# A change to a kernel

A Trainium2 kernel in raw Bass. Each change is traced through the code before it is run; then its result is given, and at the end why.

## The inputs

From the reference program:

~~~python
kernel_name = 'mk_perceiver_d1_seqx_r4_20a85d'
~~~

The reference program's inputs, by name, type and shape:

~~~text
x: float32 [8, 64, 256]
ctx_768: float32 [8, 1601, 192]
mask_BxS2_bk0: bool [8, 1601]
L0_xattn_ln_x_g: float32 [192]
L0_xattn_ln_x_b: float32 [192]
L0_xattn_ln_l_g: float32 [256]
L0_xattn_ln_l_b: float32 [256]
L0_xattn_qn_g: float32 [64]
L0_xattn_kn_g: float32 [64]
L0_xattn_Wq: float32 [256, 256]
L0_xattn_Wkv: float32 [512, 192]
L0_xattn_Wlkv: float32 [512, 256]
L0_xattn_Wo: float32 [256, 256]
L0_xattn_bo: float32 [256]
L0_attn_mu0: float32 [256]
L0_attn_W_x0: float32 [160, 256]
L0_attn_W_x2: float32 [256, 160]
L0_attn_x_bias: float32 [5, 256]
L0_attn_W_r: float32 [128, 256]
L0_attn_W_w1: float32 [64, 256]
L0_attn_W_w2: float32 [128, 64]
L0_attn_b_w2: float32 [128]
L0_attn_W_k: float32 [128, 256]
L0_attn_W_v: float32 [256, 256]
L0_attn_W_g: float32 [256, 256]
L0_attn_bonus: float32 [4, 32]
L0_attn_gn_weight: float32 [256]
L0_attn_gn_bias: float32 [256]
L0_attn_W_o: float32 [256, 256]
L0_ffn_gate_w: float32 [16, 256]
L0_ffn_e_bias: float32 [16]
L0_ffn_gate_proj: float32 [16, 128, 256]
L0_ffn_up_proj: float32 [16, 128, 256]
L0_ffn_down_proj: float32 [16, 256, 128]
L0_ffn_shared_gate_w: float32 [128, 256]
L0_ffn_shared_up_w: float32 [128, 256]
L0_ffn_shared_down_w: float32 [256, 128]
~~~

## The kernel

This version passes the check below. Parts that the changes do not touch are left out, as marked.

~~~python
from contextlib import ExitStack
import numpy as np
import concourse.bass as bass
from concourse import mybir
F32 = mybir.dt.float32
F32R = mybir.dt.float32r
BF16 = mybir.dt.bfloat16
U8 = mybir.dt.uint8
I32 = mybir.dt.int32
ALU = mybir.AluOpType
ACT = mybir.ActivationFunctionType
AX = mybir.AxisListType
P = 128
B, T, D = 8, 64, 256
S, DC = 1601, 192
H, DH = 4, 64
NT = B * T // P
# ... lines 18 to 22 left out
ROW = DC + 1
# ... lines 24 to 27 left out
NG = (FULL + 1) // 2 + 1
NPAIR = H // 2
NE, INTER, TOPK, TOPG, NGRP = 16, 128, 4, 2, 4
# ... lines 31 to 36 left out
def constants():
    i = np.arange(P)
    same = i[:, None] // T == i[None, :] // T
# ... lines 40 to 42 left out
    for lv in range(LEVELS):
# ... lines 44 to 47 left out
        pick[:, lv] = (u // T == queries // T) & (u // (2 * m) == queries // (2 * m)) & ((u // m) % 2 == 0)
# ... lines 49 to 55 left out
def build(nc, a, out):
    x_dram = a["x"].rearrange("b t d -> (b t) d").rearrange("(i p) d -> p i d", p=P)
    out_dram = out.rearrange("b t d -> (b t) d").rearrange("(i p) d -> p i d", p=P)
    with ExitStack() as ctx:
        def sb(name, shape, dt=F32):
            return ctx.enter_context(nc.sbuf_tensor(name, shape, dt))
        def sem(name):
            return ctx.enter_context(nc.semaphore(name))
        bank = ctx.enter_context(nc.psum_tensor("bank", [P, 8, 512], F32))
        ps = [bank[:, i, :] for i in range(8)]
# ... lines 66 to 80 left out
        ident = sb("ident", [P, P])
# ... lines 82 to 86 left out
        split_b = sb("split_b", [P, 6, B * T], F32R)
# ... lines 88 to 95 left out
        ones = sb("ones", [P, P])
        ones_row = ones[0:1, :]
# ... lines 98 to 106 left out
        qkg = sb("qkg", [P, 1])
        wo = sb("wo", [P, 2, D])
        bo = sb("bo", [1, D])
        wx0 = sb("wx0", [P, 2, 160])
# ... lines 111 to 128 left out
        xT = sb("xT", [P, 2, B * T])
        qkss = sb("qkss", [P, 2 * NT * H])
        qkr = sb("qkr", [P, 2 * NT * H])
        oT = sb("oT", [P, NPAIR, B * T])
# ... lines 133 to 141 left out
        vlat, qb, part_max, at = carve(at, (P, NT, D), (P, B * NPAIR, P), (P, 2, D))
        wkv_raw, wq, wlkv, qk, _ = carve(at_temp, (P, 2, 2 * D), (P, 2, D), (P, 2, 2 * D), (P, 2, NT, D))
        klT = big[:].rearrange("p i d -> p (i d)").rearrange("p (a k) -> p a k", a=NPAIR)
        wkT = sb("wkT", [P, NPAIR, 194])
# ... lines 146 to 156 left out
        qmax = sb("qmax", [P, NPAIR])
        lsum = sb("lsum", [P, NPAIR])
        rl = sb("rl", [P, NPAIR])
        side = sb("side", [P, 1922])
        ysb, olat, yT, diag, mbc, row_max_part, _ = carve(0, (P, NPAIR, ROW), (P, NPAIR, P), (P, 2, NPAIR, P), (P, NPAIR, P), (P, D), (P, D), of=side)
        wt, xpb, fe, _ = carve(0, (65, B * T), (32, B * T), (P, 12, NT, NE), of=side)
        experts, at = carve(0, (P, NE + 1, 3 * 2 * INTER))
        ed = experts[:, :, 4 * INTER:]
        delta, at = carve(at, (P, 2, B * T))
        at_mixed = at
        *mixed, at_tmix = carve(at, *[(P, 2, B * T)] * 5)
        aT, _ = carve(at_mixed, (P, NT, H, P))
        sil0, sil1, inter0, inter1, at_pw = carve(at_mixed, *[(P, B * T)] * 4)
        sil, inter = [sil0, sil1], [inter0, inter1]
        *tmix, at = carve(at_tmix, *[(P, B * T)] * 2)
        on, _ = carve(at_tmix - 2 * 2 * B * T, (P, NT, D))
        rblk1, _ = carve(at_tmix, (P, H, NT, P // 2))
        xpa, rT, rkT, ew, vn, sgT, ex, ruk, rblk0, at = carve(
            at, (P, B * T), (P, B * T), (P, B * T), (P, NT, 128), (P, NT, D), (P, 2, B * T), (P, LEVELS, B * T), (P, B * T), (P, H, NT, P // 2))
# ... lines 176 to 184 left out
        x_in = sem("x_in"); lat_in = sem("lat_in"); setup_in = sem("setup_in"); mixer_in = sem("mixer_in"); expert_in = sem("expert_in")
        ctx_in = [[sem(f"ctx_in{i}_{k}") for k in range(2)] for i in range(4)]; ctxT_in = [sem(f"ctxT_in{i}") for i in range(2)]; sd_in = [sem(f"sd_in{i}") for i in range(2)]
        mask_in_sem = sem("mask_in_sem"); stored = sem("stored")
        pool_const = sem("pool_const"); ones_ready = sem("ones_ready"); mask_ready = sem("mask_ready")
        ln_stats = sem("ln_stats"); ln_aggr = sem("ln_aggr"); ln_rstd = sem("ln_rstd"); ln_out = sem("ln_out")
        tok_T = sem("tok_T"); tok_T_evac = sem("tok_T_evac")
        wkv_scaled = sem("wkv_scaled"); wkv_sums = sem("wkv_sums"); wkv_ready = sem("wkv_ready"); keyq_const = sem("keyq_const"); qkg_ready = sem("qkg_ready"); wk_split = sem("wk_split")
# ... lines 192 to 198 stand in the diff
        sdT_mm = sem("sdT_mm"); sdT_evac = sem("sdT_evac")
        sd_rest = sem("sd_rest"); xs_split = sem("xs_split"); xs_rest = sem("xs_rest"); xs_early = sem("xs_early"); xs_small = sem("xs_small"); xs_side = sem("xs_side"); side_in = [sem(f"side_in{i}") for i in range(3)]
        k_mm = sem("k_mm"); k_sq = sem("k_sq"); k_ss = sem("k_ss"); k_r = sem("k_r"); s_norm = sem("s_norm"); s_max = sem("s_max")
        ls_mm = sem("ls_mm"); ls_evac = sem("ls_evac")
        max_ready = sem("max_ready"); maxT_mm = sem("maxT_mm"); max_diag = sem("max_diag"); mbc_mm = sem("mbc_mm"); mbc_evac = sem("mbc_evac")
        shifted = sem("shifted"); exp_done = sem("exp_done")
        y_part = sem("y_part"); y_mm = sem("y_mm"); y_evac = sem("y_evac"); olat_mm = sem("olat_mm"); olat_evac = sem("olat_evac")
        yT_mm = sem("yT_mm"); yT_evac = sem("yT_evac"); o_mm = sem("o_mm"); o_evac = sem("o_evac")
        res_mm = sem("res_mm"); res_add = sem("res_add")
        d_ready = sem("d_ready"); xx_ready = sem("xx_ready"); xp_mm = sem("xp_mm"); xp_act = sem("xp_act")
        wx2_zero = sem("wx2_zero"); wx2_in = sem("wx2_in"); mu_mm = sem("mu_mm"); mu_use = sem("mu_use"); mixed_even = sem("mixed_even"); mixed_odd = sem("mixed_odd")
        r_mm = sem("r_mm"); r_evac = sem("r_evac"); kk_mm = sem("kk_mm"); kk_evac = sem("kk_evac")
        w1_mm = sem("w1_mm"); w1_act = sem("w1_act"); w2_mm = sem("w2_mm"); w2_act = sem("w2_act")
        v_mm = sem("v_mm"); v_evac = sem("v_evac"); g_mm = sem("g_mm"); g_act = sem("g_act")
        e_mm = sem("e_mm"); e_act = sem("e_act"); ruk_ready = sem("ruk_ready"); dc_mm = sem("dc_mm")
        wv_centred = sem("wv_centred"); r_block = sem("r_block"); dc_evac = sem("dc_evac"); vd_ready = sem("vd_ready"); a_zero = sem("a_zero"); left_ready = sem("left_ready"); right_ready = sem("right_ready"); a_mm = sem("a_mm"); a_pick = sem("a_pick")
        av_mm = sem("av_mm"); o_sq = sem("o_sq")
        gn_var = sem("gn_var"); gn_r = sem("gn_r"); o_gated = sem("o_gated"); oT2_mm = sem("oT2_mm"); oT2_evac = sem("oT2_evac"); oT2_ready = sem("oT2_ready")
        gu_high = sem("gu_high"); gu_low = sem("gu_low"); ed_high = sem("ed_high"); ed_low = sem("ed_low")
        x_high = sem("x_high"); x_low = sem("x_low"); inter_high = sem("inter_high"); inter_low = sem("inter_low")
        gate_mm = sem("gate_mm"); gate_exp = sem("gate_exp"); comb_ready = sem("comb_ready")
        gu_mm = sem("gu_mm"); silu = sem("silu"); inter_ready = sem("inter_ready"); down_mm = sem("down_mm"); acc_done = sem("acc_done")
        pool_tick = sem("pool_tick"); vec_tick = sem("vec_tick")
# ... lines 222 to 234 left out
        groups = B * NG
        LEAD = NG + 5
        SHIFT = NG + 2
        SUM = NG + 4
        steps = groups + 2 * NG
        def lat_rows(b):
            return slice(T * (b % 2), T * (b % 2) + T)
# ... lines 242 to 256 left out
        def _(sp):
# ... lines 258 to 284 left out
            for dst, src in ((ident[:], a["c_ident"]), (cols[:], a["v_cols"]), (lnx[:], a["v_lnx"])):
# ... lines 286 to 295 left out
            mixer_weights = (
# ... lines 297 to 299 left out
                    (wx0[:], a["t_W_x0"].rearrange("(c p) n -> p c n", p=P)),
# ... lines 301 to 319 left out
            for u in range(groups):
                b, g = divmod(u, NG)
                if u + 2 < groups:
                    move_side(u + 2)
                if g == 0 and b + 2 < B:
                    if b + 2 >= 4:
                        sp.wait_ge(y_part, NG * (b - 2) + 3)
                    else:
                        sp.wait_ge(fold_mm, 4)
                        sp.wait_ge(lat_nT, 4)
# ... lines 330 to 339 left out
                if 2 * NG <= u < 2 * NG + len(mixer_weights):
                    dst, src = mixer_weights[u - 2 * NG]
                    sp.dma_start(dst, src).then_inc(mixer_in, 16)
# ... lines 343 to 346 left out
            wait_lows(sp, groups - 1)
            sp.wait_ge(xs_side, groups)
            sp.wait_ge(y_mm, B - 2)
            sp.wait_ge(k_ss, groups)
# ... lines 351 to 358 left out
        MIXER = 18 * 16
        EXPERT = 3 * 16
        @block.gpsimd
        def _(pool):
# ... lines 363 to 368 left out
            pool.memset(ones[:], 1.0).then_inc(ones_ready, 1)
# ... lines 370 to 375 left out
            pool.memset(qb[:], 0.0).then_inc(pool_const, 1)
# ... lines 377 to 382 left out
            def context_scales(b):
# ... lines 384 to 389 left out
                pool.tensor_tensor(csd[:], cve[:, k], crs[:, k], ALU.mult).then_inc(ctx_ready, 2)
            def mask_bias():
                pool.wait_ge(mask_in_sem, 16)
                pool.tensor_scalar(mask_flat[:], mask_in[:], 1.0, -MASKED, ALU.subtract, ALU.mult).then_inc(mask_ready, 1)
            def latent_rms(half):
                pool.wait_ge(lat_ss, 4 * (half + 1))
                of_half = lambda v: v[:].rearrange("p (j x) -> p j x", j=2)[:, :, 2 * H * half:2 * H * (half + 1)]
                then(pool.tensor_scalar(of_half(qkr), of_half(qkss), 1.0 / DH, 1e-16, ALU.mult, ALU.max))
# ... lines 398 to 416 left out
            def rstd_twice():
# ... lines 418 to 421 left out
                then(pool.tensor_tensor(w, v, v, ALU.mult))
                then(pool.tensor_tensor(w, w, mv[:, :, 1], ALU.mult))
                then(pool.tensor_scalar(w, w, LN_EPS, None, ALU.add))
                then(pool.tensor_tensor(w, w, neg_half[:, 0:NT], ALU.pow))
                pool.tensor_tensor(rs[:], v, w, ALU.mult).then_inc(ln_rstd, 1)
# ... lines 427 to 435 left out
            for u in range(groups):
                b, g = divmod(u, NG)
                if u + 2 < groups:
# ... lines 439 to 444 left out
                if u == 0:
                    pool.wait_ge(fold_mm, 4)
                    pool.wait_ge(vlat_mm, 2)
                    pool.wait_ge(lat_nT, 4)
# ... lines 449 to 457 left out
            for k, i in enumerate(ORDER):
                pool.wait_ge(mu_use, 2 * k + 2)
                pool.tensor_tensor(mixed[i][:, 1, :], tmix[1][:], xT[:, 1, :], ALU.add).then_inc(mixed_odd, 1)
# ... lines 461 to 468 left out
            pool.tensor_tensor(vd.rearrange("p i (h d) -> p (i h) d", h=H), vn.rearrange("p i (h d) -> p (i h) d", h=H),
                               dcoef[:].rearrange("p i h -> p (i h)").unsqueeze(2).broadcast_to([P, NT * H, DH]), ALU.mult).then_inc(vd_ready, 1)
# ... lines 471 to 476 left out
            for h in range(2):
                pool.wait_ge(gn_var, h + 1)
                part = slice(2 * H * h, 2 * H * (h + 1))
                then(pool.tensor_scalar(hs[:, 2, part], hs[:, 1, part], 1.0 / DH, LN_EPS, ALU.mult, ALU.add))
# ... lines 481 to 492 left out
        def _(pe):
            def mm(out_, l, r, start=True, stop=True, shared=False):
                return nc.tensor.matmul(out_, l, r, start=start, stop=stop, skip_group_check=shared)
            def keep_warm(to, n):
                for _ in range(n):
                    mm(to[:, 0:2 * P], ident[:], wo[:, 0, :])
            LATENT_BANK = (2, 3, 6, 7)
            def weight_sums():
                pe.wait_ge(pool_const, 1)
                pe.wait_ge(wkv_scaled, 1)
                for c in range(2):
                    mm(ps[4][:], ones[0:CH[c], :], wkv[0:CH[c], c, :], c == 0, c == 1)
# ... lines 505 to 507 left out
            def turn_latents():
                pe.wait_ge(ln_out, NT)
                for i in range(NT):
                    for c in range(2):
                        last = nc.tensor.transpose(ps[c][:, i * P:(i + 1) * P], big[:, i, c * P:(c + 1) * P], ident[:])
                last.then_inc(tok_T, 1)
            def latent_queries(i):
                pe.wait_ge(tok_T_evac, 2)
                pe.wait_ge(lat_in, LATENT)
                to = ps[LATENT_BANK[i]]
                for c in range(2):
                    mm(to[:, 0:D], xT[:, c, i * P:(i + 1) * P], wq[:, c, :], c == 0, c == 1)
                for c in range(2):
                    last = mm(to[:, D:2 * D], xT[:, c, i * P:(i + 1) * P], wlkv[:, c, 0:D], c == 0, c == 1)
                last.then_inc(lat_mm, 1)
            def latent_values(k):
                for i in (2 * k, 2 * k + 1):
                    for c in range(2):
# ... lines 526 to 537 stand in the diff
                    for c in range(2):
                        last = nc.tensor.transpose(ps[4][:, pair * 194 + c * P:pair * 194 + c * P + TWIN[c]],
                                                   wkv[0:TWIN[c], c, pair * P:(pair + 1) * P], ident[0:TWIN[c], 0:TWIN[c]])
                last.then_inc(wkT_mm, 1)
            def turn_sd(b):
                pe.wait_ge(ctx_ready, 2 * (b + 1))
                if b == 1:
                    pe.wait_ge(ls_evac, 1)
                elif b:
                    pe.wait_ge(mbc_evac, b - 1)
                to = misc if b else ps[5]
                nc.tensor.transpose(to[0:FULL + 1, 0:P], csd[:], ident[:]).then_inc(sdT_mm, 1)
            def fold_queries():
                pe.wait_ge(wkT_evac, 1)
# ... lines 552 to 557 stand in the diff
                if b == 4:
                    pe.wait_ge(sdT_evac, 3)
                else:
                    pe.wait_ge(o_evac, 2 * (b - 4))
                for c in range(2):
                    for pair in range(NPAIR):
                        last = mm(misc[0:TWIN[c], (2 * c + pair) * P:(2 * c + pair + 1) * P], wkT[:, pair, c * P:c * P + TWIN[c]], qb[:, b * NPAIR + pair, :])
# ... lines 565 to 590 left out
            def latent_scores(b):
                if b == 0:
                    pe.wait_ge(lat_kT_evac, 1)
                for pair in range(NPAIR):
                    last = mm(spare_bank(b)[lat_rows(b), pair * P:(pair + 1) * P], klT[:, pair, b * T:(b + 1) * T], qb[:, b * NPAIR + pair, :])
                last.then_inc(ls_mm, 1)
            def turn_max(b):
# ... lines 598 to 606 left out
                for pair in range(NPAIR):
                    last = nc.tensor.transpose(misc[:, pair * P:(pair + 1) * P], row_max_part[:, pair * P:(pair + 1) * P], ident[:])
                last.then_inc(maxT_mm, 1)
            def spread_max(b):
                pe.wait_ge(max_diag, b + 1)
                mm(misc[:, 0:D], ones[:], diag[:].rearrange("p j k -> p (j k)")).then_inc(mbc_mm, 1)
            def context_sum(m):
# ... lines 614 to 617 left out
                for t in tiles(g):
                    r = rows(t)
                    for pair in range(NPAIR):
                        last = mm(y_bank[:, pair * D:pair * D + ROW], sn[b % 2][0:r, t, pair * P:(pair + 1) * P], xh[b % 4][0:r, t, :],
                           t == 0 and pair == 0, False, shared=True)
                last.then_inc(y_part, 1)
                if g == NG - 1:
                    for pair in range(NPAIR):
                        last = mm(y_bank[:, pair * D + ROW:pair * D + ROW + 1], lat_tile(b)[:, pair * P:(pair + 1) * P], ones[lat_rows(b), 0:1],
                                  False, pair == NPAIR - 1, shared=True)
                    last.then_inc(y_mm, 1)
            def latent_out(b):
# ... lines 630 to 635 left out
                for pair in range(NPAIR):
                    last = mm(misc[:, pair * P:(pair + 1) * P], lat_tile(b)[:, pair * P:(pair + 1) * P], vlat[lat_rows(b), b // 2, pair * P:(pair + 1) * P])
                last.then_inc(olat_mm, 1)
            def turn_sum(b):
# ... lines 640 to 643 left out
                for c in range(2):
                    for pair in range(NPAIR):
                        last = nc.tensor.transpose(misc[0:HEIGHT[c], (2 * c + pair) * P:(2 * c + pair + 1) * P], ysb[:, pair, c * P:c * P + HEIGHT[c]], ident[:])
                last.then_inc(yT_mm, 1)
            def head_out(b):
                pe.wait_ge(yT_evac, 2 * (b + 1))
                for pair in range(NPAIR):
                    to = misc[:, pair * P:(pair + 1) * P]
                    v = slice(D + pair * P, D + (pair + 1) * P)
                    mm(to, wkv[:, 0, v], yT[:, 0, pair, :], True, False)
                    mm(to, wkv[0:HEIGHT[1], 1, v], yT[0:HEIGHT[1], 1, pair, :], False, False)
                    last = mm(to, olat[:, pair, :], ident[:], False, True)
                last.then_inc(o_mm, 1)
            def project(i, to):
                pe.wait_ge(o_evac, 4 * (i + 1) if i else 8)
                if i == 0:
                    pe.wait_ge(mixer_in, MIXER)
                for c in range(NPAIR):
                    mm(to, oT[:, c, i * P:(i + 1) * P], wo[:, c, :], c == 0, False)
                last = mm(to, ones_row, bo[:], False, True)
                if i % 2:
                    last.then_inc(res_mm, 1)
            def turn_tokens(k, to):
                pe.wait_ge(ln_out, normed(1 + k))
                for i in (2 * (k % 2), 2 * (k % 2) + 1):
# ... lines 669 to 682 stand in the diff
            weight_sums()
            turn_latents()
            for i in range(NT):
                latent_queries(i)
            turn_key_weights()
            latent_values(0)
            latent_values(1)
            turn_sd(0)
            turn_queries()
            fold_queries()
            for u in range(steps):
                b, g = divmod(u, NG)
                if u < groups:
                    keys(u)
                if g == 0 and b < B:
                    latent_scores(b)
                if g == 0 and 2 <= b <= 5:
                    refold_queries(b + 2)
                if g == 0 and b == 6:
                    project(0, misc[:, 0:D])
# ... lines 703 to 716 stand in the diff
                    spread_max(b - 1)
                if g == 3 and 2 <= b <= B + 1:
                    latent_out(b - 2)
                if g == 4 and b == 7:
# ... lines 721 to 731 stand in the diff
                for c in range(2):
                    s = 2 * k + c
                    if s >= 4:
                        pe.wait_ge(mu_use, s - 3)
                    if i < 4:
                        mm(ps[s % 4][:], wx2a[:, i, c * P:(c + 1) * P], xpa[:]).then_inc(mu_mm, 1)
# ... lines 738 to 746 left out
            for c in range(2):
                last = mm(ps[5][0:64, :], ww1[:, c, :], mixed[1][:, c, :], c == 0, c == 1)
# ... lines 749 to 751 left out
            for c in range(2):
                last = mm(ps[4][:], wr[:, c, :], mixed[0][:, c, :], c == 0, c == 1)
# ... lines 754 to 760 left out
            for c in range(2):
                last = mm(ps[6][:], wk[:, c, :], mixed[2][:, c, :], c == 0, c == 1)
# ... lines 763 to 779 left out
            def values(k):
                wait_mixed(3)
                pe.wait_ge(wv_centred, 1)
                for i in (2 * k, 2 * k + 1):
                    for c in range(2):
                        last = mm(ps[k][:, (i % 2) * D:(i % 2 + 1) * D], mixed[3][:, c, i * P:(i + 1) * P], wv[:, c, :], c == 0, c == 1)
                last.then_inc(v_mm, 1)
            def gates(k):
# ... lines 788 to 790 left out
                for c in range(2):
                    last = mm(ps[2 + k][:], wg[:, c, k * P:(k + 1) * P], mixed[4][:, c, :], c == 0, c == 1)
# ... lines 793 to 811 left out
            def own_values(half):
                pe.wait_ge(vd_ready, 1)
                pe.wait_ge(a_pick, LEVELS - 1)
                for i in (2 * half, 2 * half + 1):
                    mm(ps[4 + half][:, (i % 2) * D:(i % 2 + 1) * D], ident[:], vd[:, i, :], i % 2 == 0, False, shared=True)
            def weigh(half):
                pe.wait_ge(a_pick, LEVELS)
                for i in (2 * half, 2 * half + 1):
                    for h in range(H):
                        last = mm(ps[4 + half][:, (i % 2) * D + h * DH:(i % 2) * D + (h + 1) * DH], aT[:, i, h, :], vn[:, i, h * DH:(h + 1) * DH],
                                  False, i % 2 == 1 and h == H - 1, shared=True)
                last.then_inc(av_mm, 1)
            def turn_gated(half):
                pe.wait_ge(o_gated, half + 1)
                for i in (2 * half, 2 * half + 1):
                    for c in range(2):
                        last = nc.tensor.transpose(ps[6 + half][:, c * 2 * P + (i % 2) * P:c * 2 * P + (i % 2 + 1) * P], on[:, i, c * P:(c + 1) * P], ident[:])
# ... lines 829 to 847 left out
            keep_warm(ps[0], 5)
# ... lines 849 to 852 left out
            keep_warm(ps[0], 5)
# ... lines 854 to 863 left out
            keep_warm(ps[7], 2)
            PASSES = ((0, 0), (1, 0), (0, 1))
            def gate_up(e, half):
# ... lines 867 to 870 left out
                part = slice(half * 2 * P, (half + 1) * 2 * P)
                for j in range(2):
                    for s, (x_, w_) in enumerate(PASSES):
                        for c in range(2):
                            last = mm(ps[2 * e + j][:, part], gu_part[e][w_][:, j, c * INTER:(c + 1) * INTER], x_part[x_][:, c, part], s == 0 and c == 0, s == 2 and c == 1)
                    if half:
                        last.then_inc(gu_mm, 1)
            gate_up(0, 0)
            turn_tokens(3, ps[5])
            gate_up(1, 0)
# ... lines 881 to 886 stand in the diff
                for i in range(NT):
                    if e >= 2 and i % 2 == 0:
                        pe.wait_ge(acc_done, (e - 2) * NT + i + 2)
                    for s, (x_, w_) in enumerate(PASSES):
                        last = mm(ps[4 + 2 * (e % 2) + i // 2][:, (i % 2) * D:(i % 2 + 1) * D], inter_part[x_][:, i * P:(i + 1) * P], down_part[e % 2][w_], s == 0, s == 2)
                    if i % 2:
# ... lines 893 to 905 left out
        def _(act):
            A = nc.scalar.activation
            def evac_latents():
                act.wait_ge(setup_in, SETUP)
                act.wait_ge(tok_T, 1)
                for c in range(2):
                    A(xT[:, c, :], ps[c][:], ACT.Identity, bias=lnl_b[:, c:c + 1], scale=lnl_g[:, c:c + 1]).then_inc(tok_T_evac, 1)
            def square_latents(i):
                act.wait_ge(lat_mm, i + 1)
                A(kn_sq(i), ps[(2, 3, 6, 7)[i]][:], ACT.Square).then_inc(lat_sq, 1)
            def evac_values(k):
                act.wait_ge(vlat_mm, k + 1)
# ... lines 918 to 929 stand in the diff
                act.wait_ge(fold_mm, j + 1)
                A(keyq[0:TWIN[c], 2 * c, 1:5, pair * P:(pair + 1) * P], ps[FOLD_BANK[j]][0:TWIN[c], :].rearrange("p (b q) -> p b q", b=4), ACT.Copy).then_inc(fold_high, 1)
            def refold_high_part(b):
                act.wait_ge(refold_mm, b - 3)
                for c in range(2):
                    last = A(keyq[0:TWIN[c], 2 * c, b % 4 + 1, :], misc[0:TWIN[c], 2 * c * P:2 * (c + 1) * P], ACT.Copy)
                last.then_inc(refold_high, 1)
            def twin(lo, hi):
                for j in range(2):
                    last = A(keyq[96:P, 2 + j, lo:hi, :], keyq[32 * j:32 * j + 32, 2, lo:hi, :].bitcast(F32), ACT.Copy)
                last.then_inc(key_twin, 1)
            def evac_sd(b):
# ... lines 942 to 944 left out
                A(sd_part[:, 0, :], (misc if b else ps[5])[0:FULL + 1, 0:P], ACT.Copy)
                A(sdT[:], (misc if b else ps[5])[0:FULL + 1, 0:P], ACT.Copy).then_inc(sdT_evac, 1)
            def split_high(n):
# ... lines 948 to 955 left out
                A(xs[n % 3][:, 0, 0:k], ctxT[b % 2][:, 0, 256 * g:256 * g + k], ACT.Copy).then_inc(xs_split, 1)
            def split_small(n):
# ... lines 958 to 961 left out
                A(xs[n % 3][0:96, 2:4, 0:k], ctxT[b % 2][0:96, 1:2, 256 * g:256 * g + k].broadcast_to([96, 2, k]), ACT.Copy).then_inc(xs_small, 1)
            def scale_context(n):
# ... lines 964 to 968 left out
                for t in tiles(g):
                    A(xh[b % 4][0:rows(t), t, 0:DC], xh[b % 4][0:rows(t), t, 0:DC], ACT.Copy, scale=crs[0:rows(t), b % 2, t:t + 1])
# ... lines 971 to 985 left out
            def evac_max(b):
# ... lines 987 to 989 left out
                A(mbc[:], misc[:, 0:D], ACT.Copy).then_inc(mbc_evac, 1)
            def evac_latent_scores(b):
# ... lines 992 to 995 left out
                A(lat_tile(b), spare_bank(b)[lat_rows(b), 0:D], ACT.Copy, scale=DH ** -0.5).then_inc(ls_evac, 1)
            def evac_turned_sum(b):
                act.wait_ge(yT_mm, b + 1)
                for c in range(2):
                    A(yT[0:HEIGHT[c], c, :, :], misc[0:HEIGHT[c], 2 * c * P:2 * (c + 1) * P].rearrange("p (j q) -> p j q", j=NPAIR), ACT.Copy).then_inc(yT_evac, 1)
            def evac_heads(b):
                act.wait_ge(o_mm, b + 1)
                for h in range(2):
                    part = slice(h * DH, (h + 1) * DH)
                    A(oT[part, :, b * T:(b + 1) * T], misc[part, 0:2 * P].rearrange("p (j k) -> p j k", j=NPAIR)[:, :, h * T:(h + 1) * T], ACT.Copy).then_inc(o_evac, 1)
            def evac_tokens(k, bank):
                act.wait_ge(tok_T, 2 + k)
                A(xT[:, :, (k % 2) * 2 * P:(k % 2 + 1) * 2 * P], bank[:].rearrange("p (c k) -> p c k", c=2), ACT.Copy).then_inc(tok_T_evac, 1)
            def first_tanh(half):
                part = slice(half * 2 * P, (half + 1) * 2 * P)
                act.wait_ge(xp_mm, half + 1)
# ... lines 1012 to 1014 left out
            A(early_out[:], ones[:, 0:1], ACT.Copy)
# ... lines 1016 to 1019 left out
            A(wkT[:], ps[4][:, 0:388].rearrange("p (j k) -> p j k", j=NPAIR), ACT.Copy).then_inc(wkT_evac, 1)
# ... lines 1021 to 1031 left out
            for u in range(steps):
# ... lines 1033 to 1035 left out
                if 0 <= u - SUM < groups:
                    exponentials(u - SUM)
                if u + 2 < groups:
# ... lines 1039 to 1041 left out
                if u < groups:
                    scale_context(u)
                if u < groups:
                    square_keys(u)
                if g == 5 and u + 2 < groups:
# ... lines 1047 to 1064 left out
            act.wait_ge(mixer_in, MIXER)
# ... lines 1066 to 1071 left out
            A(rT[:], ps[4][:], ACT.Copy).then_inc(r_evac, 1)
            for h in range(H):
                last = A(rhead[h // 2][:, h % 2, :], ps[4][:], ACT.Copy, scale=headsel[:, h:h + 1])
# ... lines 1075 to 1078 left out
            A(rkT[:], ps[6][:], ACT.Copy).then_inc(kk_evac, 1)
            for s in range(2 * NT):
# ... lines 1081 to 1084 left out
                A(ex[:, first:last_lv, i * P:(i + 1) * P], ps[4 + s % 4][:, 0:n * P].rearrange("p (l n) -> p l n", l=n), ACT.Exp, scale=-1.0).then_inc(e_act, 1)
            for j in range(2):
                act.wait_ge(v_mm, j + 1)
                A(vn[:, 2 * j:2 * j + 2, :], ps[j][:], ACT.Copy).then_inc(v_evac, 1)
                if j == 0:
                    act.wait_ge(dc_mm, 1)
                    A(dcoef[:].rearrange("p i h -> p (i h)"), ps[3][:, 0:NT * H], ACT.Copy).then_inc(dc_evac, 1)
# ... lines 1092 to 1094 left out
            def gate_up_high(e):
                if e >= 2:
                    act.wait_ge(gu_mm, 2 * (e - 1))
                A(gu_part[e % 2][0].rearrange("p a b -> p (a b)"), experts[:, e, 0:512], ACT.Copy).then_inc(gu_high, 1)
            def down_high(e):
                if e >= 2:
                    act.wait_ge(down_mm, 2 * (e - 1))
                A(down_part[e % 2][0], ed[:, e, :], ACT.Copy).then_inc(ed_high, 1)
# ... lines 1103 to 1106 left out
            for half in range(2):
                tl = slice(2 * half, 2 * half + 2)
                act.wait_ge(av_mm, half + 1)
                A(big[:, tl, :], ps[4 + half][:].rearrange("p (i d) -> p i d", i=2), ACT.Square).then_inc(o_sq, 1)
            for half in range(2):
                act.wait_ge(oT2_mm, half + 1)
                for c in range(2):
                    A(oT2[:, c, half * 2 * P:(half + 1) * 2 * P], ps[6 + half][:, c * 2 * P:(c + 1) * 2 * P], ACT.Identity,
                      bias=gnb[:, c:c + 1], scale=gnw[:, c:c + 1]).then_inc(oT2_evac, 1)
            for half in range(2):
                evac_tokens(2 + half, ps[4 + half])
                part = slice(half * 2 * P, (half + 1) * 2 * P)
                A(x_part[0][:, :, part], ps[4 + half][:].rearrange("p (c k) -> p c k", c=2), ACT.Copy).then_inc(x_high, 1)
            act.wait_ge(gate_mm, 2)
            A(fe[:, 0], ps[6][:, 0:NT * NE], ACT.Exp, scale=-1.0).then_inc(gate_exp, 1)
            for e in range(NE + 1):
# ... lines 1123 to 1131 left out
                A(inter_part[0], inter[e % 2][:], ACT.Copy).then_inc(inter_high, 1)
# ... lines 1133 to 1135 left out
        def _(dve):
# ... lines 1137 to 1150 left out
            def norm_apply(n, src, dst):
                dve.wait_ge(ln_rstd, n + 1)
                for i in range(*NORMS[n]):
                    V.tensor_scalar(dst[:, i, :], src[:, i, :], mv[:, i, 0:1], rs[:, i:i + 1], ALU.subtract, ALU.mult).then_inc(ln_out, 1)
# ... lines 1155 to 1170 left out
                    last = V.bn_aggr(cmv[0:rows(t), b % 2, t, :], cst[0:rows(t), n % 2, i, :])
                if g in (2, NG - 1):
                    last.then_inc(caggr, 1)
            def latent_sums(i):
                dve.wait_ge(lat_sq, i + 1)
                sq = kn_sq(i).rearrange("p (j h d) -> p j h d", j=2, h=H)
                for j in range(2):
# ... lines 1178 to 1189 stand in the diff
                    last = V.tensor_copy(klT[:, pair, :], ps[6 + pair][:])
                last.then_inc(lat_kT_evac, 1)
            def fold_low_part(j):
                pair, c = divmod(j, 2)
                dve.wait_ge(fold_high, j + 1)
                part = slice(pair * P, (pair + 1) * P)
# ... lines 1196 to 1209 left out
            def key_sums(n):
# ... lines 1211 to 1218 left out
                V.scalar_tensor_tensor(kg_[0:r, n % 2, 0:k], cve[0:r, b % 2, 2 * g:2 * g + k].unsqueeze(2).broadcast_to([r, k, H]), DH * 1e-16,
                                       kss[0:r, n % 2, 0:k], ALU.mult, ALU.max).then_inc(k_ss, 1)
            def norm_scores(n):
# ... lines 1222 to 1226 left out
                V.tensor_tensor(sn[b % 2][0:r, 2 * g:2 * g + k, :].rearrange("p t (h q) -> p t h q", h=H),
                                bank[0:r, key_banks(n):key_banks(n) + k, D:2 * D].rearrange("p t (h q) -> p t h q", h=H),
                                kr[0:r, n % 2, 0:k].unsqueeze(3).broadcast_to([r, k, H, T]), ALU.mult).then_inc(s_norm, 1)
# ... lines 1230 to 1249 left out
            def max_diagonal(b):
                dve.wait_ge(maxT_mm, b + 1)
                then(V.tensor_reduce(qmax[:], misc[:, 0:D].rearrange("p (j k) -> p j k", j=NPAIR), AX.X, ALU.max))
                V.tensor_tensor(diag[:], ident[:].unsqueeze(1).broadcast_to([P, NPAIR, P]), qmax[:].unsqueeze(2).broadcast_to([P, NPAIR, P]), ALU.mult).then_inc(max_diag, 1)
# ... lines 1254 to 1263 left out
            def evac_sum(b):
                dve.wait_ge(y_mm, b + 1)
                y = y_bank.rearrange("p (j d) -> p j d", j=NPAIR)
# ... lines 1267 to 1270 left out
                V.tensor_tensor(ysb[:], y[:, :, 0:ROW], rl[:].unsqueeze(2).broadcast_to([P, NPAIR, ROW]), ALU.mult).then_inc(y_evac, 1)
            def evac_latent_out(b):
# ... lines 1273 to 1275 left out
                V.tensor_tensor(olat[:], misc[:, 0:2 * P].rearrange("p (j d) -> p j d", j=NPAIR), rl[:].unsqueeze(2).broadcast_to([P, NPAIR, P]), ALU.mult).then_inc(olat_evac, 1)
            def residual_stats(half, from_):
                tl = slice(2 * half, 2 * half + 2)
# ... lines 1279 to 1282 left out
            def differences(half):
                dve.wait_ge(tok_T_evac, 3 + half)
                part = slice(half * 2 * P, (half + 1) * 2 * P)
                for c in range(2):
                    xv = xT[:, c, part].rearrange("p (b t) -> p b t", t=T)
                    dv = delta[:, c, part].rearrange("p (b t) -> p b t", t=T)
                    V.tensor_tensor(dv[:, :, 1:T], xv[:, :, 0:T - 1], xv[:, :, 1:T], ALU.subtract)
                    V.tensor_scalar(dv[:, :, 0:1], xv[:, :, 0:1], -1.0, None, ALU.mult).then_inc(d_ready, 1)
                for c in range(2):
                    dve.wait_ge(d_ready, 2 * half + c + 1)
                    V.scalar_tensor_tensor(mixed[0][:, c, part], delta[:, c, part], mu0[:, c:c + 1], xT[:, c, part], ALU.mult, ALU.add).then_inc(xx_ready, 1)
# ... lines 1294 to 1301 left out
            for c in range(2):
                last = V.tensor_scalar(wkv[0:CH[c], c, :], wkv_raw[0:CH[c], c, :], lnx_g[0:CH[c], c:c + 1], None, ALU.mult)
            last.then_inc(wkv_scaled, 1)
            V.tensor_tensor(qkg[:], qg[:], kg[:], ALU.mult).then_inc(qkg_ready, 1)
# ... lines 1306 to 1309 left out
            for c in range(2):
                last = V.scalar_tensor_tensor(wkv[0:CH[c], c, :], ps[4][0:CH[c], :], -1.0 / DC, wkv[0:CH[c], c, :], ALU.mult, ALU.add)
# ... lines 1312 to 1318 left out
                V.tensor_tensor(keyq[0:HEIGHT[c], 2 * c + 1, 0, :], wkv[0:HEIGHT[c], c, 0:D], keyq[0:HEIGHT[c], 2 * c, 0, :].bitcast(F32), ALU.subtract)
            for j in range(2):
                last = V.tensor_copy(keyq[96:P, 2 + j, 0, :], keyq[32 * j:32 * j + 32, 2, 0, :].bitcast(F32))
            last.then_inc(wk_split, 1)
            for n in range(1, NG):
                group_stats(n)
            for i in range(NT):
# ... lines 1326 to 1331 stand in the diff
            for n in range(NG, LEAD):
                group_stats(n)
            for u in range(steps):
                b, g = divmod(u, NG)
                if u == 6 * NG + 1:
                    residual_stats(0, misc)
                if u == 7 * NG + 2:
                    dve.wait_ge(ls_mm, B)
                    norm_apply(1, X, big)
                if g not in (2, 3) and 0 <= u - SHIFT < groups:
                    shift_scores(u - SHIFT)
                if g == 4 and 2 <= b <= B + 1:
                    evac_latent_out(b - 2)
                if u < groups:
# ... lines 1346 to 1351 left out
                    evac_sum(b - 2)
                if g == 1 and 1 <= b <= B:
                    max_diagonal(b - 1)
                if g in (2, 3) and 0 <= u - SHIFT < groups:
                    shift_scores(u - SHIFT)
                if 0 <= u - 1 < groups:
                    norm_scores(u - 1)
# ... lines 1359 to 1365 stand in the diff
            dve.wait_ge(mixer_in, MIXER)
            by_head = lambda v: v[:].rearrange("p c (h d) -> p (c h) d", h=H)
            then(V.tensor_reduce(wv_mean[:, 0, :], by_head(wv), AX.X, ALU.add))
            then(V.tensor_scalar(wv_mean[:, 1, :], wv_mean[:, 0, :], 1.0 / DH, None, ALU.mult))
            V.tensor_tensor(by_head(wv), by_head(wv), wv_mean[:, 1, :].unsqueeze(2).broadcast_to([P, 2 * H, DH]), ALU.subtract).then_inc(wv_centred, 1)
            for k, i in enumerate(ORDER):
                for c in range(2):
# ... lines 1373 to 1376 left out
                    V.scalar_tensor_tensor(tmix[c][:], ps[s % 4][:], xbias[:, c, i:i + 1], delta[:, c, :], ALU.add, ALU.mult).then_inc(mu_use, 1)
                    if c == 1:
                        dve.wait_ge(mu_use, s)
                        V.tensor_tensor(mixed[i][:, 0, :], tmix[0][:], xT[:, 0, :], ALU.add).then_inc(mixed_even, 1)
# ... lines 1381 to 1383 left out
            V.scalar_tensor_tensor(ruk[:], rT[:], bonus[:, 0:1], rkT[:], ALU.mult, ALU.mult).then_inc(ruk_ready, 1)
            def left_side(lv):
# ... lines 1386 to 1388 left out
                V.tensor_tensor(left(ex[:, lv, :]), left(ex[:, lv, :]), left(rkT), ALU.mult).then_inc(left_ready, 1)
            def right_side(lv):
# ... lines 1391 to 1399 left out
                for k in range(2):
                    last = V.tensor_tensor(rblk[lv % 2][:, 2 * k:2 * k + 2].rearrange("p h i q -> p h (i q)").rearrange("p h (n m) -> p h n m", m=m),
                                           each.unsqueeze(1).broadcast_to([P, 2, B * T // (2 * m), m]),
                                           rhead[k].rearrange("p h (n s m) -> p h n s m", s=2, m=m)[:, :, :, 1], ALU.mult)
# ... lines 1404 to 1418 left out
            def normalise(half):
                part = slice(2 * H * half, 2 * H * (half + 1))
                dve.wait_ge(gn_r, half + 1)
                V.tensor_tensor(heads(on, half), ps[4 + half][:].rearrange("p (x d) -> p x d", d=DH),
                                hs[:, 2, part].unsqueeze(2).broadcast_to([P, 2 * H, DH]), ALU.mult).then_inc(o_gated, 1)
            def gate(half):
                dve.wait_ge(oT2_evac, 2 * (half + 1))
                dve.wait_ge(g_act, 2)
                part = slice(half * 2 * P, (half + 1) * 2 * P)
                V.tensor_tensor(oT2[:, :, part], oT2[:, :, part], sgT[:, :, part], ALU.mult).then_inc(oT2_ready, 1)
            def residual_mixer(half):
                tl = slice(2 * half, 2 * half + 2)
# ... lines 1431 to 1437 left out
            def tokens_low(half):
                dve.wait_ge(x_high, half + 1)
                part = slice(half * 2 * P, (half + 1) * 2 * P)
# ... lines 1441 to 1459 left out
            def gated(e):
                dve.wait_ge(silu, e + 1)
                dve.wait_ge(gu_mm, 2 * e + 2)
                V.tensor_tensor(inter[e % 2][:], sil[e % 2][:], ps[2 * (e % 2) + 1][:], ALU.mult).then_inc(inter_ready, 1)
# ... lines 1464 to 1466 left out
            def accumulate(e, tls):
                for i in tls:
# ... lines 1469 to 1472 left out
                    if e >= 1:
                        V.scalar_tensor_tensor(acc[:, i, :], y, fe[:, 7, i, e - 1:e], acc[:, i, :], ALU.mult, ALU.add).then_inc(acc_done, 1)
# ... lines 1475 to 1493 left out
            def ranks(src, n, table, w_, dst):
                other = src.unsqueeze(2).broadcast_to([P, NT, n, n])
                own = src.unsqueeze(3).broadcast_to([P, NT, n, n])
                V.tensor_tensor(w_[0], other, own, ALU.is_gt)
                then(V.tensor_tensor(w_[1], other, own, ALU.is_equal))
                m_ = lambda k: w_[k].rearrange("p i a b -> p i (a b)")
                then(V.tensor_tensor(m_(1), m_(1), table.unsqueeze(1).broadcast_to([P, NT, n * n]), ALU.mult))
# ... lines 1501 to 1510 stand in the diff
                gated_low(1)
                accumulate(0, range(NT))
            def third():
                gated(2)
                gated_low(2)
            then(V.tensor_scalar(flat(5), flat(4), 0.0, None, ALU.add))
# ... lines 1517 to 1525 left out
            then(V.scalar_tensor_tensor(flat(6), flat(8), TAKEN, flat(2), ALU.is_equal, ALU.mult))
# ... lines 1527 to 1529 left out
            then(V.tensor_scalar(hs[:, 0, 12:12 + NT], hs[:, 0, 8:8 + NT], 2.5, None, ALU.mult))
            then(V.tensor_tensor(F(7), F(6), hs[:, 0, 12:12 + NT].unsqueeze(2).broadcast_to([P, NT, NE]), ALU.mult))
            accumulate(1, range(NT))
            for e in range(3, NE + 1):
                gated(e)
# ... lines 1535 to 1538 left out
def kernel(**inputs):
# ... lines 1540 to 1543 left out
    halves = lambda k, n: f[k].reshape(2, n).T
# ... lines 1545 to 1553 left out
    for k, src in (("t_Wkv", "L0_xattn_Wkv"), ("t_Wq", "L0_xattn_Wq"), ("t_Wlkv", "L0_xattn_Wlkv"), ("t_Wo", "L0_xattn_Wo"),
# ... lines 1555 to 1557 left out
        arrays[k] = np.ascontiguousarray(f[src].T)
# ... lines 1559 to 1564 left out
    arrays["p_mask"] = np.ascontiguousarray(np.concatenate([lead, mask[:, FULL * P:], np.ones((B, MROW - S), np.int32)], axis=1).reshape(P, MPIECE))
# ... lines 1566 to 1571 left out
    out = nc.dram_tensor("out_0", (B, T, D), F32, kind="ExternalOutput").ap()
# ... lines 1573 to 1575 left out
~~~

## The check

Each version is built for the chip and then run in the instruction-level simulator with its race detector on. The run must end, and the outputs must be finite and agree with the reference within bounds. A version can fail by a data race, a semaphore race, a deadlock, NaN or inf, wrong values, a read of memory that it has not written, or a refusal by the build. The simulator fills memory that was never written with NaN and refuses most reads of bytes that still belong to an earlier tile.

## Change 1, to the kernel above

~~~diff
--- before.py
+++ after.py
@@ -192,7 +192,7 @@
         wkT_mm = sem("wkT_mm"); wkT_evac = sem("wkT_evac")
         lat_mm = sem("lat_mm"); vlat_mm = sem("vlat_mm"); vlat_evac = sem("vlat_evac")
         lat_sq = sem("lat_sq"); lat_ss = sem("lat_ss"); lat_r = sem("lat_r"); lat_n = sem("lat_n")
-        lat_nT = sem("lat_nT"); lat_nT_evac = sem("lat_nT_evac"); lat_kT_evac = sem("lat_kT_evac")
+        lat_nT = sem("lat_nT"); lat_nT_evac = sem("lat_nT_evac"); lat_kT_evac = sem("lat_kT_evac"); second_evac = sem("second_evac")
         fold_mm = sem("fold_mm"); fold_high = sem("fold_high"); fold_low = sem("fold_low")
         refold_mm = sem("refold_mm"); refold_high = sem("refold_high"); refold_low = sem("refold_low"); key_twin = sem("key_twin")
         cstat = sem("cstat"); caggr = sem("caggr"); ctx_ready = sem("ctx_ready")
@@ -526,12 +526,25 @@
                         last = mm(ps[k][:, (i % 2) * D:(i % 2 + 1) * D], xT[:, c, i * P:(i + 1) * P], wlkv[:, c, D:2 * D], c == 0, c == 1)
                 last.then_inc(vlat_mm, 1)
             def turn_queries():
+                def turn(j, pair, i):
+                    return nc.tensor.transpose(ps[LATENT_BANK[2 * j + pair]][:, i * P:(i + 1) * P], qk[:, j, i, pair * P:(pair + 1) * P], ident[:])
                 pe.wait_ge(lat_n, 2)
-                for j in range(2):
-                    for pair in range(NPAIR):
-                        for i in range(NT):
-                            last = nc.tensor.transpose(ps[LATENT_BANK[2 * j + pair]][:, i * P:(i + 1) * P], qk[:, j, i, pair * P:(pair + 1) * P], ident[:])
-                        last.then_inc(lat_nT, 1)
+                for pair in range(NPAIR):
+                    for i in (0, 1):
+                        turn(0, pair, i)
+                pe.wait_ge(wkT_evac, 1)
+                for _ in range(10):
+                    mm(ps[4][:, 0:P], ones[:], ones[:])
+                pe.wait_ge(lat_n, 3)
+                for pair in range(NPAIR):
+                    for i in (2, 3):
+                        last = turn(0, pair, i)
+                    last.then_inc(lat_nT, 1)
+                pe.wait_ge(lat_n, 4)
+                for pair in range(NPAIR):
+                    for i in range(NT):
+                        last = turn(1, pair, i)
+                    last.then_inc(lat_nT, 1)
             def turn_key_weights():
                 pe.wait_ge(wkv_ready, 3)
                 for pair in range(NPAIR):
@@ -552,6 +565,8 @@
                 pe.wait_ge(lat_nT_evac, 1)
                 pe.wait_ge(sdT_evac, 1)
                 for pair in range(NPAIR):
+                    if pair:
+                        pe.wait_ge(second_evac, 1)
                     for c in range(2):
                         mm(ps[FOLD_BANK[2 * pair + c]][0:TWIN[c], :], wkT[:, pair, c * P:c * P + TWIN[c]], qb[:, pair:pair + 4 * NPAIR:NPAIR, :]).then_inc(fold_mm, 1)
             def refold_queries(b):
@@ -669,14 +684,16 @@
                     for c in range(2):
                         last = nc.tensor.transpose(to[:, c * 2 * P + (i % 2) * P:c * 2 * P + (i % 2 + 1) * P], big[:, i, c * P:(c + 1) * P], ident[:])
                 last.then_inc(tok_T, 1)
-            def first_rates(half):
+            def first_rates(half, k):
                 part = slice(half * 2 * P, (half + 1) * 2 * P)
                 pe.wait_ge(xx_ready, 2 * (half + 1))
                 for c in range(2):
-                    mm(ps[2 * half][:, 0:2 * P], wx0[:, c, 0:P], mixed[0][:, c, part], c == 0, c == 1)
-                for c in range(2):
-                    last = mm(ps[2 * half + 1][0:32, 0:2 * P], wx0[:, c, P:160], mixed[0][:, c, part], c == 0, c == 1)
-                last.then_inc(xp_mm, 1)
+                    if k == 0:
+                        mm(ps[2 * half][:, 0:2 * P], wx0[:, c, 0:P], mixed[0][:, c, part], c == 0, c == 1)
+                    else:
+                        last = mm(ps[2 * half + 1][0:32, 0:2 * P], wx0[:, c, P:160], mixed[0][:, c, part], c == 0, c == 1)
+                if k:
+                    last.then_inc(xp_mm, 1)
             pe.wait_ge(ones_ready, 1)
             for _ in range(24):
                 mm(misc[:, 0:P], ones[:], ones[:])
@@ -703,14 +720,19 @@
                     project(1, misc[:, D:2 * D])
                 if g == 0 and b == B:
                     project(2, ps[5][:, 0:D])
-                if g == 3 and b + 1 < B:
-                    turn_sd(b + 1)
+                if g == 5 and b == B + 1:
+                    pe.wait_ge(mixer_in, MIXER)
+                    first_rates(0, 0)
                 if g == 5 and 2 <= b <= B + 1:
                     turn_sum(b - 2)
+                if g == 5 and b == B + 1:
+                    first_rates(0, 1)
                 if g == 6 and 2 <= b <= B + 1:
                     head_out(b - 2)
                 if 0 <= u - SUM < groups:
                     context_sum(u - SUM)
+                if g == 3 and b + 1 < B:
+                    turn_sd(b + 1)
                 if g == 1 and 1 <= b <= B:
                     turn_max(b - 1)
                 if g == 2 and 1 <= b <= B:
@@ -721,11 +743,11 @@
                     pe.wait_ge(olat_evac, 6)
                     turn_tokens(0, misc)
             project(3, ps[5][:, D:2 * D])
-            first_rates(0)
-            keep_warm(ps[6], 4)
+            keep_warm(ps[6], 11)
             turn_tokens(1, ps[4])
-            keep_warm(ps[6], 3)
-            first_rates(1)
+            keep_warm(ps[6], 6)
+            first_rates(1, 0)
+            first_rates(1, 1)
             pe.wait_ge(xp_act, 4)
             def rates(k):
                 i = ORDER[k]
@@ -881,6 +903,7 @@
             router(1)
             gate_up(0, 1)
             gate_up(1, 1)
+            keep_warm(ps[7], 3)
             def down(e):
                 pe.wait_ge(inter_low, e + 1)
                 pe.wait_ge(ed_low, e + 1)
@@ -918,12 +941,11 @@
                 A(vlat[:, 2 * k:2 * k + 2, :].rearrange("p i d -> p (i d)"), ps[k][:], ACT.Copy).then_inc(vlat_evac, 1)
             def evac_queries():
                 act.wait_ge(qkg_ready, 1)
-                for pair in range(NPAIR):
-                    act.wait_ge(lat_nT, pair + 1)
-                    for h in range(2):
-                        part = slice(h * DH, (h + 1) * DH)
-                        last = A(qb[part, pair::NPAIR, h * T:(h + 1) * T], ps[2 + pair][part, :].rearrange("p (b t) -> p b t", b=B), ACT.Copy,
-                                 scale=qkg[part, 0:1])
+                act.wait_ge(lat_nT, 1)
+                for h in range(2):
+                    part = slice(h * DH, (h + 1) * DH)
+                    last = A(qb[part, 0::NPAIR, h * T:(h + 1) * T], ps[2][part, :].rearrange("p (b t) -> p b t", b=B), ACT.Copy,
+                             scale=qkg[part, 0:1])
                 last.then_inc(lat_nT_evac, 1)
             def fold_high_part(j):
                 pair, c = divmod(j, 2)
@@ -1178,12 +1200,19 @@
                     V.tensor_reduce(qkss[:, (j * NT + i) * H:(j * NT + i + 1) * H], sq[:, j], AX.X, ALU.add).then_inc(lat_ss, 1)
             def scale_latents(half):
                 dve.wait_ge(lat_r, half + 1)
-                for i in (2 * half, 2 * half + 1):
-                    for j in range(2):
+                for j in range(2):
+                    for i in (2 * half, 2 * half + 1):
                         last = V.tensor_tensor(qk[:, j, i, :].rearrange("p (h d) -> p h d", h=H),
                                                ps[(2, 3, 6, 7)[i]][:, j * D:(j + 1) * D].rearrange("p (h d) -> p h d", h=H),
                                                qkr[:, (j * NT + i) * H:(j * NT + i + 1) * H].unsqueeze(2).broadcast_to([P, H, DH]), ALU.mult)
-                last.then_inc(lat_n, 1)
+                    last.then_inc(lat_n, 1)
+            def evac_second_queries():
+                dve.wait_ge(qkg_ready, 1)
+                dve.wait_ge(lat_nT, 2)
+                for h in range(2):
+                    part = slice(h * DH, (h + 1) * DH)
+                    last = V.tensor_scalar(qb[part, 1::NPAIR, h * T:(h + 1) * T], ps[3][part, :].rearrange("p (b t) -> p b t", b=B), qkg[part, 0:1], None, ALU.mult)
+                last.then_inc(second_evac, 1)
             def evac_latent_keys():
                 for pair in range(NPAIR):
                     dve.wait_ge(lat_nT, 3 + pair)
@@ -1326,6 +1355,7 @@
                 latent_sums(i)
             scale_latents(0)
             scale_latents(1)
+            evac_second_queries()
             evac_latent_keys()
             for j in range(4):
                 fold_low_part(j)
@@ -1359,7 +1389,8 @@
                     running_max(u - 1)
                 if u + LEAD < groups:
                     group_stats(u + LEAD)
-            differences(0)
+                if u == groups - 1 + SHIFT:
+                    differences(0)
             residual_stats(1, ps[5])
             norm_apply(2, X, big)
             differences(1)
@@ -1501,10 +1532,10 @@
                 then(V.tensor_tensor(m_(1), m_(1), m_(0), ALU.add))
                 then(V.tensor_reduce(dst, w_[1].rearrange("p i a b -> p (i a) b"), AX.X, ALU.add))
             gwv = [gw[:, k].rearrange("p i (a b) -> p i a b", a=4) for k in range(2)]
+            gated(0)
             ranks(fg[:, 7], NGRP, gbefore[:], gwv, fg[:, 0].rearrange("p i g -> p (i g)"))
             then(V.tensor_scalar(fg[:, 1].rearrange("p i g -> p (i g)"), fg[:, 0].rearrange("p i g -> p (i g)"), float(TOPG), None, ALU.is_lt))
             then(V.tensor_tensor(flat(4).rearrange("p (g e) -> p g e", e=4), q4, G(1).broadcast_to([P, NT * NGRP, 4]), ALU.mult))
-            gated(0)
             gated_low(0)
             def second():
                 gated(1)
~~~

### Trace

1. The hunks, in order.
- Semaphore `second_evac` is added.
- `turn_queries`: staged waits `lat_n` 2, 3, 4; ten matmuls into `ps[4][:, 0:P]` after `wkT_evac`; banks 2, 3, 6, 7.
- `fold_queries`: pair 1 waits `second_evac`.
- `first_rates(half, k)`: split by k, banks `2*half` and `2*half+1`, semaphore `xp_mm`.
- PE loop: `turn_sd` moves below `context_sum`; `first_rates(0, ·)` enters at g 5, b 9.
- PE tail: `keep_warm(ps[6])` becomes 11 and 6; two `first_rates(1, ·)` calls.
- `keep_warm(ps[7], 3)` goes before `down`.
- ACT `evac_queries`: only pair 0 (bank 2, even `qb` rows).
- DVE `scale_latents`: j outside, four `lat_n` increments; new `evac_second_queries`.
- DVE `differences(0)` moves into the loop at u = groups-1+SHIFT.
- DVE `gated(0)` moves ahead of `ranks`.

2. `lat_n`. `scale_latents(0)` gives 1 after `qk[:,0,0:2]` and 2 after `qk[:,1,0:2]`; `scale_latents(1)` gives 3 and 4. All increments come from one DVE queue in order. PE waits 2, then writes banks 2 and 3. Those banks held latents 0 and 1, both j halves, and value 2 covers both reads. ACT's squares of them precede through `lat_sq`, `lat_ss` and `lat_r`. Meanwhile DVE reads banks 6 and 7, which are different banks.

3. At `lat_n` 3, `qk[:,0,2:4]` is complete, so `turn(0, pair, 2..3)` is fed. `lat_nT` becomes 1 after bank 2 is full and 2 after bank 3 is full, since PE matmuls complete in program order. At `lat_n` 4 DVE has finished with banks 6 and 7, and only then are they written, giving `lat_nT` 3 and 4. `dve.wait_ge(lat_nT, 3 + pair)` still matches.

4. Do the ten matmuls into bank 4 meet another engine? That bank holds the key-weight transposes until `A(wkT[:], ps[4][:, 0:388]...)`, whose increment is `wkT_evac`, and PE waits for it. DVE's read of bank 4 for the centring precedes `wkv_ready`, on which `turn_key_weights` waited. `ones` was already used on PE after `ones_ready`. Could the wait hang? It needs ACT to reach the wkT copy before `evac_queries`. The copy is printed first and lines 1021-1031 follow; the calls around it are left out. PE issues `turn_key_weights` ahead of `turn_queries`, so `wkT_mm` is posted. The printed order shows no cycle.

5. The `qb` halves. ACT waits `lat_nT` 1 and writes rows `0::2` from bank 2; PE may be writing bank 3 then. DVE waits `lat_nT` 2 and writes rows `1::2` from bank 3, while PE is in banks 6 and 7. The shapes are [64, 8, 64] on both sides. The operands are one PSUM tensor input, an SBUF output and a [64, 1] scalar `qkg`, legal on VectorE; `qkg_ready` is waited for the same-engine write. Is Pool's zeroing of `qb` ordered before the DVE write? PE waited `pool_const` in `weight_sums` before any transpose, and DVE waits PE's `lat_nT`. It is ordered.

6. The readers of `qb`. Fold pair 0 uses rows 0, 2, 4, 6 after `lat_nT_evac`; pair 1 uses 1, 3, 5, 7 after `second_evac`. `latent_scores` and `refold_queries` come later on PE, behind both waits. DVE posts `second_evac` before `evac_latent_keys` and before `fold_low_part(0)`, so `fold_mm` 3 and 4 can arrive. There is no cycle.

7. Does a pair 0 fold bank equal bank 3, which DVE may still be reading? `lat_nT_evac` used to cover both banks 2 and 3 and now covers bank 2 only. `FOLD_BANK` is left out. Pair 1 is guarded against DVE's read of bank 3 whatever its banks are. For pair 0 this stays open but has no printed collision.

8. The loop numbers. FULL is 12 for S=1601, so NG=7, groups=56, SHIFT=9, SUM=11, steps=70. `differences(0)` runs at DVE u=64; `first_rates(0,0)` at PE u=68. The DVE wait is `tok_T_evac` 3: two from `evac_latents`, one from the tokens turned at PE u=53 (g 4, b 7). That is far behind, so there is no deadlock. PE's `xx_ready` 2 is fed at DVE u=64, which depends on nothing from PE u=68.

9. Banks 0 and 1 at PE u=68. `keys` ended at u=55, and DVE `norm_scores(55)` ran at u=56, before `differences(0)` in the same queue, so `xx_ready` orders those reads. `context_sum(55)` was at u=66. For `mixer_in`, `project(0)` at b 6 already waited for MIXER. `last` is bound whenever k is 1. Each of the two accumulation groups has its own bank, and `turn_sum(7)` between them writes `misc`. `xp_mm` still rises once per half.

10. The shared memory under `delta` and `mixed[0]`. Experts take 17·768·4 = 52,224 bytes, so `delta` spans 52,224 to 56,320 and `mixed[0]` 56,320 to 60,416. At DVE u=64, PE may still owe `context_sum` 49 to 55, reading `xh[3]` and `sn[1]`, and `latent_out(7)`, reading `vlat`. Does the new early write hit them? The context carve, lines 133-141, is left out. One printed hint is that the SP tail waits `y_mm` B-2 = 6 together with `xs_side` and `k_ss`; lines 351-358 after it are also left out. A gate of 6 fits `xh[0]` and `xh[1]` ending inside the expert range. If the buffers lie in order, `xh[2]` starts at or past 52,224, is 13·193·4 = 10,036 bytes long, and ends past 60,416. Batch 6 finishes at PE u=59, and `evac_sum(6)`, called with b=8, precedes u=64 on DVE and waits `y_mm` 7. Under that layout the write is safe, though the layout itself is inferred.

11. `turn_sd(b+1)` after `context_sum` at g 3. For u=17, `context_sum(6)` needs exponentials that ACT issues near the top of its iteration, ahead of the printed splitting. The place of `evac_sd` in ACT's loop is left out. The `misc` order remains `spread_max` at g 2, `turn_sd`, then `latent_out`. No printed wait makes a cycle.

12. The tail. `project(3)` waits `o_evac` 16, which follows batch 7's whole chain, so bank 6 is free for the longer warm-up. `turn_tokens(1, ps[4])` keeps its `ln_out` wait. `first_rates(1, ·)` uses banks 2 and 3 after `xx_ready` 4.

13. `keep_warm(ps[7], 3)`: gate logits are read from `ps[6][:, 0:NT*NE]`, gate/up uses banks 0 to 3, tokens banks 4 and 5. An earlier `keep_warm(ps[7], 2)` already wrote bank 7, and `down(1)` on the same PE queue overwrites later. Nothing printed reads bank 7 in between.

14. `gated(0)` waits `silu` 1 and `gu_mm` 2. PE posts `gu_mm` from `gate_up(0,1)` and ACT posts `silu` after it, without needing the ranks, and `inter_ready` cannot disturb `vec_tick`. `gated_low(0)` still follows it. The rank operations' `then` chain is unchanged.

15. Weighing. The handshakes added for the queries count out exactly. The riskiest new access is the early write of `delta` and `mixed[0]` at DVE u=64; it rests on `evac_sum(6)`'s `dve.wait_ge(y_mm, b + 1)` and the inferred layout. The pair 0 fold bank is second. A race is the likeliest failure, but the printed lines point to a pass.

Verdict before the run: it passes the check (chance of passing: 75 in 100).

### Result

The version passed the check.

## Why change 1 passed

A near version read memory that it had not written, or went out of bounds:

~~~text
RuntimeError: Attempt to read data for sbuf tensor wo (id: 23) accessed memory that's uninitialized
~~~

From that version to this one:

~~~diff
--- before.py
+++ after.py
@@ -534,5 +534,6 @@
                         turn(0, pair, i)
                 pe.wait_ge(wkT_evac, 1)
-                keep_warm(ps[4], 6)
+                for _ in range(10):
+                    mm(ps[4][:, 0:P], ones[:], ones[:])
                 pe.wait_ge(lat_n, 3)
                 for pair in range(NPAIR):
~~~

The place that could most easily have broken is the filler between the two query turns, because it runs very early on PE. In the near version it was `keep_warm(ps[4], 6)`, whose body is `mm(to[:, 0:2 * P], ident[:], wo[:, 0, :])`. The message names `wo` as uninitialized, which fits: the first printed PE wait for the mixer weights is `pe.wait_ge(mixer_in, MIXER)` in `project(0)`, called at g 0, b 6, long after `turn_queries`. The printed SP loop starts those loads only from `2 * NG <= u`.

The passing version issues `mm(ps[4][:, 0:P], ones[:], ones[:])` instead. Pool writes that operand with `pool.memset(ones[:], 1.0).then_inc(ones_ready, 1)`, and PE has already passed `pe.wait_ge(ones_ready, 1)`. The output bank is free because `pe.wait_ge(wkT_evac, 1)` stands before the filler.

The deciding rule comes from the message and the code: an operand of a plain matmul must be written before its first read, even where the product is thrown away. The longer `keep_warm` calls in the tail do read `wo`, but they follow `project(0)` and its mixer wait on the same queue.

The trace in hindsight. The forecast was right. Step 4 decided it: `ones` "was already used on PE after `ones_ready`", with bank 4 guarded by `wkT_evac`. Step 12 cleared bank 6 for the longer warm-up but never asked who writes `wo`; the mixer wait quoted in step 9 answers it. Step 7 rested on the unprinted `FOLD_BANK`, step 10 on an inferred carve layout, and steps 4 and 11 on unprinted ACT call order. The pass shows that, in the simulator, the pair 0 fold banks, the early write of `delta` and `mixed[0]`, and the moved `turn_sd` caused no reported race or hang. It settles none of them on the chip.

To carry over. When warm-up matmuls are added or moved earlier, check every operand the helper reads, not only the bank it writes, against the load or memset that PE has already waited for.
